# A change to a kernel

A Trainium2 kernel in Tile for eight cores. Each change is traced through the code before it is run; then its result is given, and at the end why.

## The inputs

From the reference program:

~~~python
kernel_name = 'mk_xattn_ffn_d1_seqx_r8_073fe8'
~~~

The reference program's inputs, by name, type and shape, before any split over the cores:

~~~text
x: bfloat16 [8, 128, 256]
ctx_512: bfloat16 [8, 128, 64]
L0_xattn_Wq: bfloat16 [256, 256]
L0_xattn_Wkv_expand: bfloat16 [512, 64]
L0_xattn_Wout: bfloat16 [256, 256]
L0_ffn_gate_weight: bfloat16 [8, 256]
L0_ffn_gate_lora_A: bfloat16 [16, 256]
L0_ffn_gate_lora_B: bfloat16 [8, 16]
L0_ffn_gate_up_proj: bfloat16 [8, 256, 256]
L0_ffn_down_proj: bfloat16 [8, 128, 256]
L0_ffn_gup_lora_A: bfloat16 [8, 16, 256]
L0_ffn_gup_lora_B: bfloat16 [8, 256, 16]
L0_ffn_down_lora_A: bfloat16 [8, 16, 128]
L0_ffn_down_lora_B: bfloat16 [8, 256, 16]
~~~

## The kernel

This version passes the check below.

~~~python
import math
from contextlib import ExitStack
import concourse.tile as tile
from concourse import mybir
from concourse.libnrt import (
    PhysicalAddress,
    get_dma_mask_from_physical,
    logical_to_physical_core_id,
)
BF = mybir.dt.bfloat16
F32 = mybir.dt.float32
U32 = mybir.dt.uint32
ALU = mybir.AluOpType
ACTF = mybir.ActivationFunctionType
AX = mybir.AxisListType
NEG = -1.0e30
EPS_HI = 207.0 / 4096.0
def input_shard_spec():
    ax = ("core_a", "core_b", "hbm")
    return {"x": (ax, None, None), "ctx_512": (ax, None, None)}
def kernel(tc, ins, outs):
    nc = tc.nc
    out = outs[0]
    V, S, G, T = nc.vector, nc.scalar, nc.gpsimd, nc.tensor
    with ExitStack() as stack:
        sb = stack.enter_context(tc.sbuf_pool(name="sb", bufs=1))
        ps = stack.enter_context(tc.psum_pool(name="ps", bufs=1))
        def st(shape, dt=BF, name=None):
            return sb.tile(shape, dt, name=name, tag=name)
        def bank(name, tag, dt=F32):
            return ps.tile([128, 512 if dt == F32 else 1024], dt, name=name, tag=tag)
        def mm(o, l, r, start=False):
            T.matmul(o, lhsT=l, rhs=r, start=start, stop=True, skip_group_check=True)
        def evac(eng, o, i):
            if eng is S:
                S.copy(o, i)
            else:
                eng.tensor_copy(o, i)
        x_sb = st([128, 256], name="x_sb")
        ctx_sb = st([128, 64], name="ctx_sb")
        wq_sb = st([128, 2, 256], name="wq_sb")
        wkv_sb = st([128, 4, 64], name="wkv_sb")
        wout_sb = st([128, 2, 256], name="wout_sb")
        gw_sb = st([8, 256], name="gw_sb")
        gA_sb = st([16, 256], name="gA_sb")
        gBT_sb = st([16, 8], name="gBT_sb")
        gup_sb = st([128, 2, 8, 256], name="gup_sb")
        down_sb = st([128, 8, 256], name="down_sb")
        uA_sb = st([128, 256], name="uA_sb")
        uB_sb = st([128, 2, 8, 16], name="uB_sb")
        dA_sb = st([128, 128], name="dA_sb")
        dB_sb = st([128, 2, 8, 16], name="dB_sb")
        mine = st([128, 256], name="mine")
        every = st([128, 7, 256], name="every")
        ident = st([128, 128], name="ident")
        maskS = st([128, 128], name="maskS")
        maskT = st([128, 128], name="maskT")
        cmat = st([128, 2, 256], name="cmat")
        o256 = st([128, 128], name="o256")
        msk = st([128, 2], F32, name="msk")
        msk2 = st([128, 2], F32, name="msk2")
        iota8 = st([128, 2, 8], F32, name="iota8")
        mhalf = st([128, 1], F32, name="mhalf")
        epc = st([128, 2], name="epc")
        eps = st([128, 1], F32, name="eps")
        vE = st([128, 16, 17], name="vE")
        dAp = st([128, 1152], name="dAp")
        ENG = mybir.EngineType
        with tc.manual_schedule():
            def ld(o, i, slow=False):
                nc.sync.dma_start(out=o, in_=i, allow_slow_non_contiguous=slow)
            ld(x_sb[:], ins["x"][0])
            ld(wkv_sb[:].rearrange("p c l -> p (c l)"), ins["L0_xattn_Wkv_expand"][:, :].rearrange("(p c) l -> p (c l)", p=128))
            ld(wq_sb[:], ins["L0_xattn_Wq"][:, :].rearrange("(c p) h -> p c h", p=128))
            ld(ctx_sb[:], ins["ctx_512"][0])
            ld(wout_sb[:], ins["L0_xattn_Wout"][:, :].rearrange("(c p) h -> p c h", p=128))
            ld(uA_sb[:], ins["L0_ffn_gup_lora_A"][:, :, :].rearrange("e r h -> (e r) h"))
            ld(dA_sb[:], ins["L0_ffn_down_lora_A"][:, :, :].rearrange("e r i -> (e r) i"))
            for c in range(2):
                ld(uB_sb[:, c], ins["L0_ffn_gup_lora_B"][:, c * 128:(c + 1) * 128, :].rearrange("e p r -> p e r"), slow=True)
            for c in range(2):
                ld(dB_sb[:, c], ins["L0_ffn_down_lora_B"][:, c * 128:(c + 1) * 128, :].rearrange("e p r -> p e r"), slow=True)
            ld(down_sb[:, 6:8], ins["L0_ffn_down_proj"][6:8].rearrange("e i h -> i e h"))
            for hc in range(2):
                ld(gup_sb[:, hc], ins["L0_ffn_gate_up_proj"][:, hc * 128:(hc + 1) * 128, :].rearrange("e p o -> p e o"))
            ld(down_sb[:, 0:6], ins["L0_ffn_down_proj"][0:6].rearrange("e i h -> i e h"))
            S.preload_act_table_set("natural_log_exp_and_others")
            wz = st([128, 128], name="wz")
            V.memset(wz[:], 0.0)
            V.memset(ident[:], 1.0)
            V.memset(maskS[:], 0.0)
            V.memset(maskT[:], 0.0)
            G.affine_select(out=ident[:], in_=ident[:], pattern=[[-1, 128]], compare_op=ALU.is_equal, fill=0.0, base=0, channel_multiplier=1)
            G.affine_select(out=maskS[:], in_=maskS[:], pattern=[[-1, 128]], compare_op=ALU.is_ge, fill=NEG, base=0, channel_multiplier=1)
            G.affine_select(out=maskT[:], in_=maskT[:], pattern=[[1, 128]], compare_op=ALU.is_ge, fill=NEG, base=0, channel_multiplier=-1)
            V.memset(eps[:], 1e-5)
            V.memset(mhalf[:], -0.5)
            V.memset(epc[:, 0:1], EPS_HI)
            V.memset(epc[:, 1:2], 16.0 * math.sqrt(1e-5) - EPS_HI)
            V.memset(vE[:, :, 16:17], 1.0)
            V.memset(o256[:], 1.0 / 256.0)
            for e2 in range(2):
                V.tensor_reduce(out=msk[:, e2:e2 + 1], in_=ident[:].rearrange("p (b e d) -> p e b d", e=2, d=16)[:, e2], axis=AX.XY, op=ALU.add)
            V.memset(cmat[:], -1.0 / 256.0)
            V.tensor_scalar_mul(msk2[:], msk[:], 2.0)
            G.dma_start(out=gw_sb[:], in_=ins["L0_ffn_gate_weight"][:, :])
            G.dma_start(out=gA_sb[:], in_=ins["L0_ffn_gate_lora_A"][:, :])
            G.dma_start(out=gBT_sb[:], in_=ins["L0_ffn_gate_lora_B"][:, :].rearrange("e r -> r e"), allow_slow_non_contiguous=True)
            G.iota(iota8[:], pattern=[[0, 2], [1, 8]], base=0, channel_multiplier=0, allow_small_or_imprecise_dtypes=True)
            G.affine_select(out=cmat[:], in_=cmat[:], pattern=[[128, 2], [-1, 256]], compare_op=ALU.not_equal, fill=255.0 / 256.0, base=0, channel_multiplier=1)
            G.memset(every[:].bitcast(F32), 0.0)
            G.memset(dAp[:].bitcast(F32), 0.0)
            gB2 = st([16, 8], name="gB2")
            G.tensor_scalar(out=gB2[:], in0=gBT_sb[:], scalar1=2.0, scalar2=None, op0=ALU.mult)
            cstack = ExitStack()
            cc = cstack.enter_context(tc.collective(replica_groups=[list(range(8))], shared_outs=[every[:]], sems=1))
            bc4 = lambda t: t[:].unsqueeze(1).to_broadcast([128, 4, 128])
            pS, pT = {}, {}
            def warm(o, n):
                for _ in range(n):
                    mm(o, ident[:], ident[:], start=True)
            for j in range(3):
                pS[j] = bank(f"pS{j}", f"s{j}")
                mm(pS[j][:], ident[:], bc4(maskS), start=True)
            pw = bank("p_warm", "m0")
            warm(pw[:, 0:128], 2)
            bs1 = st([128, 6], F32, name="bs1")
            mv1 = st([128, 2], F32, name="mv1")
            lv1 = st([128, 1], F32, name="lv1")
            rs1 = st([128, 1], F32, name="rs1")
            nmean = st([128, 1], name="nmean")
            xc = st([128, 256], name="xc")
            pmean = st([128, 1], name="pmean")
            ctxT = st([64, 128], name="ctxT")
            WkT = st([64, 256], name="WkT")
            WvT = st([64, 256], name="WvT")
            WqT = st([128, 2, 256], name="WqT")
            xn = st([128, 256], name="xn")
            xnT = st([128, 256], name="xnT")
            V.bn_stats(out=bs1[:], in_=x_sb[:])
            V.bn_aggr(out=mv1[:], in_=bs1[:])
            S.activation(out=lv1[:], in_=mv1[:, 1:2], func=ACTF.Ln, bias=eps[:])
            S.activation(out=rs1[:], in_=lv1[:], func=ACTF.Exp, scale=-0.5)
            V.tensor_scalar_mul(nmean[:], mv1[:, 0:1], -1.0)
            V.tensor_scalar(out=xc[:], in0=x_sb[:], scalar1=mv1[:, 0:1], scalar2=None, op0=ALU.subtract)
            p_kv = bank("p_kv", "m1", BF)
            for c in range(4):
                T.transpose(p_kv[0:64, c * 128:128 + c * 128], wkv_sb[:, c], ident[:])
            wv = p_kv[0:64, 0:512].rearrange("p (c n) -> p n c", c=4)
            for a in range(2):
                evac(S, WkT[:, a * 128:(a + 1) * 128].rearrange("q (r n c) -> q r n c", r=4, n=8, c=4), wv[:, 0:64].rearrange("q (r a n) c -> q a r n c", r=4, a=2)[:, a])
            V.tensor_scalar(out=xn[:], in0=x_sb[:], scalar1=mv1[:, 0:1], scalar2=rs1[:], op0=ALU.subtract, op1=ALU.mult)
            V.tensor_scalar_mul(pmean[:], nmean[:], -1.0)
            p_wq = [bank("p_wq0", "t1", BF), bank("p_wq1", "s3", BF)]
            p_x = bank("p_x", "t0", BF)
            def wqT(hc):
                for oc in range(2):
                    T.transpose(p_wq[hc][:, oc * 128:(oc + 1) * 128], wq_sb[:, oc, hc * 128:(hc + 1) * 128], ident[:])
            T.transpose(p_wq[0][0:64, 512:640], ctx_sb[:], ident[:])
            wqT(0)
            wqT(1)
            for hc in range(2):
                T.transpose(p_x[:, hc * 128:(hc + 1) * 128], xn[:, hc * 128:(hc + 1) * 128], ident[:])
            for hc in range(2):
                T.transpose(p_kv[:, 512 + hc * 128:640 + hc * 128], uA_sb[:, hc * 128:(hc + 1) * 128], ident[:])
            for hc in range(2):
                evac((V, S)[hc], WqT[:, hc].rearrange("p (a r x) -> p a r x", a=2, r=4), p_wq[hc][:, 0:256].rearrange("p (r a x) -> p a r x", r=4, a=2))
            evac(V, ctxT[:], p_wq[0][0:64, 512:640])
            evac(V, xnT[:], p_x[:, 0:256])
            pk = [bank("p_k0", "m0"), bank("p_k1", "s3")]
            for a in range(2):
                mm(pk[a][:, 0:128], WkT[:, a * 128:(a + 1) * 128], ctxT[:], start=True)
            kM = st([128, 2, 2, 128], name="kM")
            for e2 in range(2):
                S.activation(out=kM[:, 0, e2], in_=pk[0][:, 0:128], func=ACTF.Copy, scale=msk[:, e2:e2 + 1])
            V.tensor_tensor(out=kM[:, 1], in0=pk[1][:, 0:128].unsqueeze(1).to_broadcast([128, 2, 128]), in1=msk[:].unsqueeze(2).to_broadcast([128, 2, 128]), op=ALU.mult)
            pq = [bank("p_q0", "t0"), bank("p_q1", "t1")]
            for a in range(2):
                for hc in range(2):
                    mm(pq[a][:, 0:128], WqT[:, hc, a * 128:(a + 1) * 128], xnT[:, hc * 128:(hc + 1) * 128], start=(hc == 0))
            qT = st([128, 2, 128], name="qT")
            for a in range(2):
                evac((S, V)[a], qT[:, a], pq[a][:, 0:128])
            gF = st([128, 2, 8], F32, name="gF")
            gC = st([128, 2, 8], F32, name="gC")
            ghl = st([128, 2, 2, 8], name="ghl")
            gT = st([128, 2, 2, 9], name="gT")
            G.memset(gT[:, 0, :, 8:9], 1.0 / 256.0)
            Wg2 = st([128, 2, 9], name="Wg2")
            p_g0 = p_kv[:].bitcast(F32)[:, 400:416]
            for hc in range(2):
                mm(p_g0[:, hc * 8:hc * 8 + 8], gw_sb[:, hc * 128:(hc + 1) * 128], ident[0:8, 0:8], start=(hc == 0))
                mm(p_g0[:, hc * 8:hc * 8 + 8], gA_sb[:, hc * 128:(hc + 1) * 128], gB2[:])
            T.transpose(p_kv[:, 864:992], dA_sb[:], ident[:])
            evac(V, gF[:].rearrange("p a e -> p (a e)"), p_g0)
            uAT = st([128, 2, 128], name="uAT")
            evac(V, uAT[:].rearrange("p a b -> p (a b)"), p_kv[:, 512:768])
            V.tensor_copy(dAp[:].rearrange("p (e x) -> p e x", x=144)[:, :, 0:16], p_kv[:, 864:992].rearrange("p (e r) -> p e r", r=16))
            evac(G, ghl[:, 0], gF[:])
            G.tensor_tensor(out=ghl[:, 1], in0=gF[:], in1=ghl[:, 0], op=ALU.subtract)
            evac(S, WvT[:].rearrange("q (n c) -> q n c", c=4), wv[:, 64:128])
            def t_mask(j, tag):
                pT[j] = bank(f"pT{j}", tag)
                mm(pT[j][:], ident[:], bc4(maskT), start=True)
            pS[3] = bank("pS3", "s3")
            mm(pS[3][:], ident[:], bc4(maskS), start=True)
            for a in range(2):
                for j in range(4):
                    mm(pS[j][:, a * 256:(a + 1) * 256], qT[32 * j:32 * j + 32, a], kM[32 * j:32 * j + 32, a].rearrange("p e k -> p (e k)"))
            negm = st([128, 4, 4], name="negm")
            pj = {}
            def red(j):
                V.tensor_reduce(out=negm[:, j], in_=pS[j][:].rearrange("p (c k) -> p c k", c=4), axis=AX.X, op=ALU.max, negate=True)
            def madd_exp(j):
                for c in range(4):
                    mm(pT[j][:, c * 128:(c + 1) * 128], negm[:, j, c:c + 1].to_broadcast([128, 128]), ident[:])
                pj[j] = st([128, 4, 128], name=f"P{j}")
                S.activation(out=pj[j][:].rearrange("p c k -> p (c k)"), in_=pT[j][:], func=ACTF.Exp, scale=0.25)
            oN = st([128, 16, 16], name="oN")
            rcp = st([128, 16], F32, name="rcp")
            pO = {}
            def pvmm(j):
                if j % 2 == 0:
                    pO[j // 2] = bank(f"pO{j // 2}", ("m0", "t1")[j // 2])
                for c in range(4):
                    h = 4 * (j % 2) + c
                    mm(pO[j // 2][:, h * 17:(h + 1) * 17], pj[j][:, c], vE[:, 4 * j + c], start=(h == 0))
            def norm(i):
                pOv = pO[i][:, 0:136].rearrange("p (h d) -> p h d", d=17)
                V.reciprocal(rcp[:, 8 * i:8 * i + 8], pOv[:, :, 16])
                V.tensor_tensor(out=oN[:, 8 * i:8 * i + 8], in0=pOv[:, :, 0:16], in1=rcp[:, 8 * i:8 * i + 8].unsqueeze(2).to_broadcast([128, 8, 16]), op=ALU.mult)
            red(0)
            red(1)
            for j, t in ((0, "m0"), (1, "t1"), (2, "t0"), (3, "m1")):
                t_mask(j, t)
            for a in range(2):
                for e2 in range(2):
                    for j in range(4):
                        c = a * 2 + e2
                        mm(pT[j][:, c * 128:(c + 1) * 128], kM[32 * j:32 * j + 32, a, e2], qT[32 * j:32 * j + 32, a])
            p_v = bank("p_v", "s0")
            p_g = p_v[:, 400:512]
            madd_exp(0)
            madd_exp(1)
            mm(p_v[:, 0:256], ctxT[:], WvT[:], start=True)
            red(2)
            madd_exp(2)
            red(3)
            WoC = st([128, 2, 256], name="WoC")
            p_wc = {}
            def wc(a):
                p_wc[a] = bank(f"p_wc{a}", ("s1", "s0")[a])
                for oc in range(2):
                    mm(p_wc[a][:, 0:256], wout_sb[:, oc, a * 128:(a + 1) * 128], cmat[:, oc], start=(oc == 0))
            p_l = bank("p_l", "s2", BF)
            p_gm = p_l[:].bitcast(F32)[:, 448:456]
            for i in range(2):
                for hc in range(2):
                    mm(p_gm, o256[:], ghl[:, i, hc], start=(i == 0 and hc == 0))
            wc(0)
            madd_exp(3)
            dAm = st([128, 2, 128], name="dAm")
            evac(V, vE[:, :, 0:16], p_v[:, 0:256].rearrange("p (h d) -> p h d", d=16))
            V.tensor_tensor(out=gC[:], in0=gF[:], in1=p_gm.unsqueeze(1).to_broadcast([128, 2, 8]), op=ALU.subtract)
            evac(G, gT[:, 0, :, 0:8], gC[:])
            G.tensor_tensor(out=gT[:, 1, :, 0:8], in0=gC[:], in1=gT[:, 0, :, 0:8], op=ALU.subtract)
            for e2 in range(2):
                G.tensor_scalar(out=dAm[:, e2], in0=dA_sb[:], scalar1=msk[:, e2:e2 + 1], scalar2=None, op0=ALU.mult)
            evac(V, WoC[:, 0], p_wc[0][:, 0:256])
            pvmm(0)
            pvmm(1)
            wc(1)
            norm(0)
            evac(V, WoC[:, 1], p_wc[1][:, 0:256])
            dB2 = st([128, 256], name="dB2")
            uB2 = st([128, 2, 256], name="uB2")
            for c in range(2):
                T.transpose(p_l[:, c * 128:128 + c * 128], dB_sb[:, c].rearrange("p e r -> p (e r)"), ident[:])
                T.transpose(p_l[:, 256 + c * 128:384 + c * 128], uB_sb[:, c].rearrange("p e r -> p (e r)"), ident[:])
            S.preload_act_table_set("silu_and_others")
            S.activation(out=dB2[:], in_=p_l[:, 0:256], func=ACTF.Copy, scale=2.0)
            def uB(e2):
                if e2 == 0:
                    S.activation(out=uB2[:, e2], in_=p_l[:, 256:512], func=ACTF.Copy, scale=msk2[:, e2:e2 + 1])
                else:
                    V.tensor_scalar(out=uB2[:, e2], in0=p_l[:, 256:512], scalar1=msk2[:, e2:e2 + 1], scalar2=None, op0=ALU.mult)
            uB(0)
            pvmm(2)
            p_oT0 = bank("p_oT0", "m1", BF)
            p_s = bank("p_s", "s1", BF)
            plg = p_s[:].bitcast(F32)[:, 500:509]
            p_m = bank("p_m", "m0", BF)
            p_g2 = p_m[:].bitcast(F32)[:, 400:418]
            oT = st([128, 2, 128], name="oT")
            xT = st([128, 256], name="xT")
            for hc in range(2):
                T.transpose(p_s[:, 256 + hc * 128:384 + hc * 128], x_sb[:, hc * 128:(hc + 1) * 128], ident[:])
            pvmm(3)
            T.transpose(p_oT0[:, 0:128], oN[:, 0:8].rearrange("p h d -> p (h d)"), ident[:])
            px2 = [bank("px2a", "t0"), bank("px2b", "t1")]
            mm(px2[0][:, 0:128], xc[:, 0:128], ident[:], start=True)
            px = bank("px", "s3")
            for a in range(2):
                for oc in range(2):
                    w = wout_sb[:, oc, a * 128:(a + 1) * 128]
                    mm(p_g2[:, a * 9:a * 9 + 9], w, gT[:, 0, oc], start=(a == 0 and oc == 0))
            norm(1)
            evac(V, oT[:, 0], p_oT0[:, 0:128])
            Dm = st([128, 2, 256], name="Dm")
            p_d = bank("p_d", "s0")
            mm(p_d[:], ident[:], down_sb[:, 6:8].rearrange("p e h -> p (e h)"), start=True)
            def x2mm(a):
                for hc in range(2):
                    mm(px2[hc][:, 0:128], WoC[:, a, hc * 128:(hc + 1) * 128], oT[:, a])
                if a:
                    mm(px[:, 0:256], ident[:], nmean[:].to_broadcast([128, 256]))
                mm(px[:, 0:256], oT[:, a], WoC[:, a])
            T.transpose(p_s[:, 0:128], oN[:, 8:16].rearrange("p h d -> p (h d)"), ident[:])
            mm(px[:, 0:256], ident[:], x_sb[:], start=True)
            for i in range(2):
                mm(px[:, 256:257], ident[:], epc[:, i:i + 1])
            mm(px2[1][:, 0:128], xc[:, 128:256], ident[:], start=True)
            x2mm(0)
            evac(V, oT[:, 1], p_s[:, 0:128])
            evac(V, xT[:], p_s[:, 256:512])
            evac(V, Wg2[:].rearrange("p a e -> p (a e)"), p_g2)
            x2mm(1)
            mm(plg[:, 8:9], ident[:], pmean[:], start=True)
            for hc in range(2):
                for i in range(2):
                    mm(plg[:, 0:8], xT[:, hc * 128:(hc + 1) * 128], gT[:, i, hc, 0:8])
            for a in range(2):
                mm(plg, oT[:, a], Wg2[:, a])
            for e2 in range(2):
                mm(p_d[:, e2 * 256:(e2 + 1) * 256], dAm[96:128, e2], dB2[96:128])
            x2T = st([128, 2, 128], name="x2T")
            evac(S, x2T[:, 0], px2[0][:, 0:128])
            evac(V, x2T[:, 1], px2[1][:, 0:128])
            uB(1)
            sq = st([128, 257], name="sq")
            ve2 = st([128, 1], F32, name="ve2")
            rs2 = st([128, 1], F32, name="rs2")
            mx = st([128, 8], F32, name="mx")
            ix = st([128, 8], U32, name="ix")
            ixf = st([128, 2], F32, name="ixf")
            dz = st([128, 1], F32, name="dz")
            th = st([128, 1], F32, name="th")
            m12 = st([128, 2, 8], F32, name="m12")
            msd = st([128, 2, 8], F32, name="msd")
            wt = st([128, 8], F32, name="wt")
            mean2 = st([128, 1], F32, name="mean2")
            S.activation(out=sq[:], in_=px[:, 0:257], func=ACTF.Square, scale=1.0 / 16.0, accum_out=ve2[:])
            G.tensor_tensor(out=rs2[:], in0=ve2[:], in1=mhalf[:], op=ALU.pow)
            V.max(out=mx[:], in_=plg[:, 0:8])
            V.tensor_copy(mean2[:], plg[:, 8:9])
            V.max_index(out=ix[:], in_max=mx[:], in_values=plg[:, 0:8])
            V.tensor_scalar(out=dz[:], in0=mx[:, 0:1], scalar1=mx[:, 1:2], scalar2=0.5, op0=ALU.subtract, op1=ALU.mult)
            V.tensor_copy(ixf[:], ix[:, 0:2])
            V.tensor_tensor(out=m12[:], in0=iota8[:], in1=ixf[:].unsqueeze(2).to_broadcast([128, 2, 8]), op=ALU.is_equal)
            V.tensor_tensor(out=msd[:, 0], in0=m12[:, 0], in1=m12[:, 1], op=ALU.add)
            V.tensor_tensor(out=msd[:, 1], in0=m12[:, 0], in1=m12[:, 1], op=ALU.subtract)
            V.tensor_scalar(out=msd[:], in0=msd[:], scalar1=rs2[:], scalar2=0.5, op0=ALU.mult, op1=ALU.mult)
            pm = px2[0][:, 256:384]
            for hc in range(2):
                mm(pm, uAT[:, hc], x2T[:, hc], start=(hc == 0))
            mT = st([128, 128], name="mT")
            evac(S, mT[:], pm)
            pgs = [bank(f"pg{q}", t) for q, t in enumerate(("m0", "s1", "t1", "m1"))]
            def gup(q, hc, start=False):
                mm(pgs[q][:], x2T[:, hc], gup_sb[:, hc, 2 * q:2 * q + 2].rearrange("p e o -> p (e o)"), start=start)
            gup(0, 0, True)
            gup(0, 1)
            for q in range(4):
                mm(pgs[q][:], mT[32 * q:32 * q + 32], uB2[32 * q:32 * q + 32].rearrange("p e o -> p (e o)"), start=(q >= 1))
            def dm(e2):
                evac(S, Dm[:, e2], p_d[:, e2 * 256:(e2 + 1) * 256])
            for q in (1, 2):
                for hc in range(2):
                    gup(q, hc)
            gup(3, 0)
            sg, hw, ph, hT = {}, {}, {}, {}
            def silu(q):
                sg[q] = st([128, 2, 128], name=f"sg{q}")
                S.activation(out=sg[q][:], in_=pgs[q][:].rearrange("p (e c i) -> p e c i", e=2, c=2)[:, :, 0], func=ACTF.Silu, scale=rs2[:])
            def gate(q):
                hw[q] = st([128, 2, 128], name=f"hw{q}")
                ph[q] = bank(f"ph{q}", ("s2", "t0", "s0", "m0")[q], BF)
                for e2 in range(2):
                    e = 2 * q + e2
                    V.scalar_tensor_tensor(out=hw[q][:, e2], in0=sg[q][:, e2], scalar=wt[:, e:e + 1], in1=pgs[q][:, e2 * 256 + 128:e2 * 256 + 256], op0=ALU.mult, op1=ALU.mult)
                    T.transpose(ph[q][:, e2 * 128:(e2 + 1) * 128], hw[q][:, e2], ident[:])
            def hTe(q):
                hT[q] = st([128, 2, 128], name=f"hT{q}")
                evac(S, hT[q][:].rearrange("p e t -> p (e t)"), ph[q][:, 0:256])
            def down(q):
                for e2 in range(2):
                    e = 2 * q + e2
                    if q < 3:
                        mm(pz, dAp[:, e * 128:(e + 1) * 128], hT[q][:, e2], start=(e == 0))
                for e2 in range(2):
                    mm(px[:, 0:256], hT[q][:, e2], down_sb[:, 2 * q + e2] if q < 3 else Dm[:, e2])
            dm(0)
            S.activation(out=th[:], in_=dz[:], func=ACTF.Tanh, scale=rs2[:])
            dm(1)
            silu(0)
            V.scalar_tensor_tensor(out=wt[:], in0=msd[:, 1], scalar=th[:], in1=msd[:, 0], op0=ALU.mult, op1=ALU.add)
            silu(1)
            gate(0)
            gup(3, 1)
            silu(2)
            hTe(0)
            gate(1)
            silu(3)
            pz = ph[0][:].bitcast(F32)[:, 256:384]
            down(0)
            hTe(1)
            gate(2)
            hTe(2)
            down(1)
            gate(3)
            hTe(3)
            down(2)
            zT = st([128, 128], name="zT")
            evac(V, zT[:], pz)
            down(3)
            mm(px[:, 0:256], zT[:], dB2[:])
            S.activation(out=mine[:], in_=px[:, 0:256], func=ACTF.Identity, bias=mean2[:])
            n_in = 0
            for arm in tc.SwitchCoreId([mybir.EngineType.Pool], n=128):
                rank = arm.logical % 8
                dst = logical_to_physical_core_id(arm.logical - rank, arm.node_id_4)
                if rank:
                    cc.remote_dma(every[:, rank - 1], mine[:], remote_sem=cc.sems[0], pid=dst % 8, routing_id=PhysicalAddress.from_phys(dst).rid, dma_engine_mask=get_dma_mask_from_physical(arm.pa.phys, dst))
                else:
                    n = 0
                    for r in range(1, 8):
                        src = logical_to_physical_core_id(arm.logical + r, arm.node_id_4)
                        n += bin(get_dma_mask_from_physical(src, dst)).count("1")
                    cc.wait_entry_barrier(synchronizes=[every[:]])
                    cc.wait_inc(cc.sems[0], n, acquire=[every[:]])
            cstack.close()
        nc.sync.dma_start(out=out[0], in_=mine[:])
        nc.sync.dma_start(out=out[1:8].rearrange("r p f -> p r f"), in_=every[:])
~~~

## The check

Each version is built for the chip and then run in the instruction-level simulator with its race detector on. The run must end, and the outputs must be finite and agree with the reference within bounds. A version can fail by a data race, a semaphore race, a deadlock, NaN or inf, wrong values, a read of memory that it has not written, or a refusal by the build. The simulator fills memory that was never written with NaN and refuses most reads of bytes that still belong to an earlier tile. Tile gives a tile its slot at its first write; tiles of one tag take their slots in the order in which the code first writes them, while other ready work may be reordered; a deadlock over slots is found when the kernel is built.

## Change 1, to the kernel above

~~~diff
--- before.py
+++ after.py
@@ -110,6 +110,8 @@
             G.affine_select(out=cmat[:], in_=cmat[:], pattern=[[128, 2], [-1, 256]], compare_op=ALU.not_equal, fill=255.0 / 256.0, base=0, channel_multiplier=1)
             G.memset(every[:].bitcast(F32), 0.0)
             G.memset(dAp[:].bitcast(F32), 0.0)
+            dAm = st([128, 2, 128], name="dAm")
+            G.memset(dAm[0:96].bitcast(F32), 0.0)
             gB2 = st([16, 8], name="gB2")
             G.tensor_scalar(out=gB2[:], in0=gBT_sb[:], scalar1=2.0, scalar2=None, op0=ALU.mult)
             cstack = ExitStack()
@@ -198,6 +200,8 @@
             V.tensor_copy(dAp[:].rearrange("p (e x) -> p e x", x=144)[:, :, 0:16], p_kv[:, 864:992].rearrange("p (e r) -> p e r", r=16))
             evac(G, ghl[:, 0], gF[:])
             G.tensor_tensor(out=ghl[:, 1], in0=gF[:], in1=ghl[:, 0], op=ALU.subtract)
+            for e2 in range(2):
+                G.tensor_scalar(out=dAm[96:128, e2], in0=dA_sb[96:128], scalar1=msk[96:128, e2:e2 + 1], scalar2=None, op0=ALU.mult)
             evac(S, WvT[:].rearrange("q (n c) -> q n c", c=4), wv[:, 64:128])
             def t_mask(j, tag):
                 pT[j] = bank(f"pT{j}", tag)
@@ -259,26 +263,23 @@
                     mm(p_gm, o256[:], ghl[:, i, hc], start=(i == 0 and hc == 0))
             wc(0)
             madd_exp(3)
-            dAm = st([128, 2, 128], name="dAm")
             evac(V, vE[:, :, 0:16], p_v[:, 0:256].rearrange("p (h d) -> p h d", d=16))
             V.tensor_tensor(out=gC[:], in0=gF[:], in1=p_gm.unsqueeze(1).to_broadcast([128, 2, 8]), op=ALU.subtract)
             evac(G, gT[:, 0, :, 0:8], gC[:])
             G.tensor_tensor(out=gT[:, 1, :, 0:8], in0=gC[:], in1=gT[:, 0, :, 0:8], op=ALU.subtract)
-            for e2 in range(2):
-                G.tensor_scalar(out=dAm[:, e2], in0=dA_sb[:], scalar1=msk[:, e2:e2 + 1], scalar2=None, op0=ALU.mult)
             evac(V, WoC[:, 0], p_wc[0][:, 0:256])
             pvmm(0)
             pvmm(1)
-            wc(1)
             norm(0)
-            evac(V, WoC[:, 1], p_wc[1][:, 0:256])
             dB2 = st([128, 256], name="dB2")
             uB2 = st([128, 2, 256], name="uB2")
             for c in range(2):
                 T.transpose(p_l[:, c * 128:128 + c * 128], dB_sb[:, c].rearrange("p e r -> p (e r)"), ident[:])
                 T.transpose(p_l[:, 256 + c * 128:384 + c * 128], uB_sb[:, c].rearrange("p e r -> p (e r)"), ident[:])
+            wc(1)
+            S.activation(out=dB2[:], in_=p_l[:, 0:256], func=ACTF.Copy, scale=2.0)
             S.preload_act_table_set("silu_and_others")
-            S.activation(out=dB2[:], in_=p_l[:, 0:256], func=ACTF.Copy, scale=2.0)
+            evac(V, WoC[:, 1], p_wc[1][:, 0:256])
             def uB(e2):
                 if e2 == 0:
                     S.activation(out=uB2[:, e2], in_=p_l[:, 256:512], func=ACTF.Copy, scale=msk2[:, e2:e2 + 1])
@@ -293,10 +294,10 @@
             p_g2 = p_m[:].bitcast(F32)[:, 400:418]
             oT = st([128, 2, 128], name="oT")
             xT = st([128, 256], name="xT")
-            for hc in range(2):
-                T.transpose(p_s[:, 256 + hc * 128:384 + hc * 128], x_sb[:, hc * 128:(hc + 1) * 128], ident[:])
             pvmm(3)
             T.transpose(p_oT0[:, 0:128], oN[:, 0:8].rearrange("p h d -> p (h d)"), ident[:])
+            for hc in range(2):
+                T.transpose(p_s[:, 256 + hc * 128:384 + hc * 128], x_sb[:, hc * 128:(hc + 1) * 128], ident[:])
             px2 = [bank("px2a", "t0"), bank("px2b", "t1")]
             mm(px2[0][:, 0:128], xc[:, 0:128], ident[:], start=True)
             px = bank("px", "s3")
@@ -309,6 +310,8 @@
             Dm = st([128, 2, 256], name="Dm")
             p_d = bank("p_d", "s0")
             mm(p_d[:], ident[:], down_sb[:, 6:8].rearrange("p e h -> p (e h)"), start=True)
+            for e2 in range(2):
+                mm(p_d[:, e2 * 256:(e2 + 1) * 256], dAm[:, e2], dB2[:])
             def x2mm(a):
                 for hc in range(2):
                     mm(px2[hc][:, 0:128], WoC[:, a, hc * 128:(hc + 1) * 128], oT[:, a])
@@ -331,8 +334,6 @@
                     mm(plg[:, 0:8], xT[:, hc * 128:(hc + 1) * 128], gT[:, i, hc, 0:8])
             for a in range(2):
                 mm(plg, oT[:, a], Wg2[:, a])
-            for e2 in range(2):
-                mm(p_d[:, e2 * 256:(e2 + 1) * 256], dAm[96:128, e2], dB2[96:128])
             x2T = st([128, 2, 128], name="x2T")
             evac(S, x2T[:, 0], px2[0][:, 0:128])
             evac(V, x2T[:, 1], px2[1][:, 0:128])
@@ -384,7 +385,7 @@
                 S.activation(out=sg[q][:], in_=pgs[q][:].rearrange("p (e c i) -> p e c i", e=2, c=2)[:, :, 0], func=ACTF.Silu, scale=rs2[:])
             def gate(q):
                 hw[q] = st([128, 2, 128], name=f"hw{q}")
-                ph[q] = bank(f"ph{q}", ("s2", "t0", "s0", "m0")[q], BF)
+                ph[q] = bank(f"ph{q}", ("s2", "t0", "m0", "s1")[q], BF)
                 for e2 in range(2):
                     e = 2 * q + e2
                     V.scalar_tensor_tensor(out=hw[q][:, e2], in0=sg[q][:, e2], scalar=wt[:, e:e + 1], in1=pgs[q][:, e2 * 256 + 128:e2 * 256 + 256], op0=ALU.mult, op1=ALU.mult)
@@ -401,7 +402,6 @@
                     mm(px[:, 0:256], hT[q][:, e2], down_sb[:, 2 * q + e2] if q < 3 else Dm[:, e2])
             dm(0)
             S.activation(out=th[:], in_=dz[:], func=ACTF.Tanh, scale=rs2[:])
-            dm(1)
             silu(0)
             V.scalar_tensor_tensor(out=wt[:], in0=msd[:, 1], scalar=th[:], in1=msd[:, 0], op0=ALU.mult, op1=ALU.add)
             silu(1)
@@ -416,6 +416,7 @@
             hTe(1)
             gate(2)
             hTe(2)
+            dm(1)
             down(1)
             gate(3)
             hTe(3)
~~~

### Trace

1. Hunks, in diff order:
   - `dAm` (SBUF, [128,2,128] bf16) is created early, and Pool memsets rows 0:96.
   - Two Pool `tensor_scalar`s fill rows 96:128 after `ghl`.
   - The old full-height fill goes. `wc(1)` (tag s0) moves behind the `p_l` transposes, `dB2` moves before the table preload, and the `WoC[:, 1]` evacuation follows.
   - The x transposes into `p_s` (s1) move behind `pvmm(3)` and the `p_oT0` transpose.
   - The `p_d` (s0) adapter matmuls move up and use all 128 rows; the old 32-row pair goes.
   - `ph` tags change from s2,t0,s0,m0 to s2,t0,m0,s1.
   - `dm(1)` moves behind `hTe(2)`.

2. Is every byte of `dAm` written before the full-height read? `G.memset(dAm[0:96].bitcast(F32), 0.0)` covers rows 0..95, both e2 halves: 256 bf16 viewed as 128 fp32 words, an even count. The loop writes `dAm[96:128, e2]` for e2=0 and 1. Together that is 128 rows by 256 elements, with nothing missing or overlapping. The operands `dA_sb[96:128]` and `msk[96:128, e2:e2 + 1]` start on the same partition as the output and lie in SBUF, so Pool may read them. `dA_sb` comes from its load and `msk` from the earlier Vector reduce.

3. Does the wider contraction change the value? The old product summed rows 96..127 of `dAm` and `dB2`, which are experts 6 and 7 separated by `msk`. The new one adds rows 0..95, where `dAm` is 0. `dB2[:]` is written on all 128 partitions from `p_l[:, 0:256]`, which both c transposes filled, so each extra term is zero times a finite number. The sum is the same.

4. Does the accumulation in s0 hold? `mm(p_d[:], ident[:], ..., start=True)` writes all 512 columns first, then e2=0 adds at 0:256 and e2=1 at 256:512, without start. By the Trainium skill's PSUM page, start clears bits over the bank and overwrites, and later flagless matmuls add where bits are set. Nothing else writes the bank between. `dB2` is issued on Scalar before this point in the text and needs only transposes already ahead on Tensor.

5. Could moving `wc(1)` tangle the s0 slot? The s0 order is pS0, p_v, p_wc1, p_d. p_v's reader, the `vE` evacuation, precedes `pvmm(0)`, which itself reads `vE`. p_wc1 is read by `evac(V, WoC[:, 1], ...)`, which on Vector follows `norm(0)`; that needs only `pvmm(0)` and `pvmm(1)`. Tensor then reaches p_d, whose slot waits for that evacuation, with nothing in the chain waiting for p_d. `WoC[:, 1]` is first used in `x2mm(1)`, later. No cycle forms.

6. Does `dB2` before the preload meet a missing function? It uses `ACTF.Copy`, and the ScalarE page says copy is in every set as filler. The table then active is natural_log_exp, which serves it.

7. Do the delayed x transposes disturb bits or another tile in s1? p_wc0's reader, `WoC[:, 0]`, is earlier on Vector. `p_s[:, 256:512]` is still written before `p_s[:, 0:128]`, and both before `plg[:, 8:9]` with start, so no transpose clears bits during the plg group. `xT` is evacuated afterwards. Columns are disjoint from plg at bf16 1000:1018.

8. Do the new `ph` tags reuse a live bank? ph[2] takes m0 after pg0, whose readers are `silu(0)` and `gate(0)`, all ahead of `gate(2)`. ph[3] takes s1 after pg1, read by `silu(1)` and `gate(1)`, ahead of `gate(3)`. pg3 sits in m1 and pg2 in t1, untouched; `gup(3, 1)` writes m1. ph[0] in s2 is as before and holds pz at fp32 256:384, beside transposes at bf16 0:256; those finish before `down(0)` starts pz. ph[1] in t0 follows pm, read into `mT`.

9. Does the late `dm(1)` still find p_d, and arrive in time? With ph[2] gone from s0, no later tile claims that bank. `dm(1)` sits on Scalar before `hTe(3)`. Its consumer is `Dm[:, e2]` in `down(3)`, traced afterwards; `dm(0)` fills the other half. Scalar waits there only on p_d matmuls long complete.

10. Weighing: reuse of m0 and s1 by ph[2] and ph[3] is the riskiest new access, closed by `gate(0)` and `gate(1)` preceding `gate(2)` and `gate(3)`. The full-height `dAm` read is closed by the memset of rows 0:96 together with the 96:128 fills. Semaphores for these moves come from Tile, and the collective tail is unaltered. No fault remains, so the forecast is a pass.

Verdict before the run: it passes the check (chance of passing: 91 in 100).

### Result

The version passed the check.

## Why change 1 passed

A near version deadlocked:

~~~text
concourse.bass_interp.DeadlockException: Deadlock detected!
Tile ph2_514 (needed by I-516, InstMatmult from kernel.py::392) is waiting for a slot of tag 's0' of pool 'ps' (bufs=1); all of that tag's slots are held by p_d_409.
If the tiles on a line above must be live at the same time, raise bufs= for their tag or give some of them another tag.
Core 0, ins I-518, InstMatmult from kernel.py::392 deadlocked waiting for instruction I-516, InstMatmult from kernel.py::392 to start in instruction I-518
Core 0, ins I-520, InstTensorCopy from kernel.py::36 deadlocked waiting for instruction I-516, InstMatmult from kernel.py::392 to complete in instruction I-520
[cut]
~~~

From that version to this one:

~~~diff
--- before.py
+++ after.py
@@ -386,5 +386,5 @@
             def gate(q):
                 hw[q] = st([128, 2, 128], name=f"hw{q}")
-                ph[q] = bank(f"ph{q}", ("s2", "t0", "s0", "m0")[q], BF)
+                ph[q] = bank(f"ph{q}", ("s2", "t0", "m0", "s1")[q], BF)
                 for e2 in range(2):
                     e = 2 * q + e2
~~~

The weak place is `dm(1)`, now behind `hTe(2)`. It is the last reader of `p_d`, which holds the only s0 slot (`bufs=1`).

With the near version's tags, `ph[2]` also takes s0. `gate(2)`'s first transpose then waits for `p_d` to be released, which needs `dm(1)`. On ScalarE, `dm(1)` sits behind `hTe(2)`, which reads `ph[2]`. The message shows the slot half: `ph2_514`, needed by I-516, waits for tag 's0' held by `p_d_409`, and I-520, an InstTensorCopy, waits for I-516. I-520 comes from line 36, which is `S.copy(o, i)` in `evac`, and the only such copy that reads `ph[2]` is the one in `hTe(2)`; the message is cut before naming `dm(1)`, whose place behind `hTe(2)` is read from the code.

The line that prevents this is `("s2", "t0", "m0", "s1")[q]`. `ph[2]` follows `pg0` in m0, whose readers `silu(0)` and `gate(0)` come before `gate(2)`. `ph[3]` follows `pg1` in s1, read by `silu(1)` and `gate(1)`. No tile claims s0 after `p_d`, so `dm(1)` may come late.

In the kernel before change 1, `ph[2]` did use s0, but `dm(1)` stood before `silu(0)`, ahead of `gate(2)`. The rule is in the code and message: one slot per tag, freed only after its tile's last reader. The PSUM skill page gives ScalarE's queue as strict FIFO.

The trace in hindsight. The forecast was right. Step 9 decided it: with `ph[2]` out of s0, "no later tile claims that bank", so `dm(1)` behind `hTe(2)` blocks nothing. Step 8 supplies the other half, the readers of `pg0` and `pg1` that free m0 and s1. Step 10 names the m0 and s1 reuse as riskiest and leaves out the s0 cycle that the near version shows. The pass settles the doubts on the full-height `dAm` read and on the moved `wc(1)` and `p_s` transposes in the simulator; no chip run is shown. No step rested on left-out lines.

To carry over. When the last read of a tile is moved later on an in-order queue, check whether a later tile of the same tag is written before that read and itself has a reader ahead of it on that queue. With one slot per tag, and that queue's order fixed in the build as `tc.manual_schedule()` fixes it here, that is a cycle.
